# A change to a kernel

A Trainium2 kernel in Tile. Each change is traced through the code before it is run; then its result is given, and at the end why.

## The inputs

The reference program's inputs, by name, type and shape:

~~~text
L0_attn_x: float32 [4, 512, 256]
L0_attn_W_K: float32 [16, 128, 256]
L0_attn_W_Q: float32 [16, 128, 256]
L0_attn_W_V: float32 [16, 128, 256]
L0_attn_W_O: float32 [256, 2048]
L0_ffn_down_w: float32 [256, 128]
L0_ffn_down_b: float32 [128]
L0_ffn_up_w: float32 [128, 256]
L0_ffn_up_b: float32 [256]
L0_ffn_router_w: float32 [256, 8]
L0_ffn_router_b: float32 [8]
L0_ffn_shared_w1: float32 [128, 128]
L0_ffn_shared_b1: float32 [128]
L0_ffn_shared_w2: float32 [128, 128]
L0_ffn_shared_b2: float32 [128]
L0_ffn_core_w: float32 [256, 256]
L0_ffn_core_b: float32 [256]
L0_ffn_e0_w1: float32 [128, 128]
L0_ffn_e0_b1: float32 [128]
L0_ffn_e0_w2: float32 [128, 128]
L0_ffn_e0_b2: float32 [128]
L0_ffn_e1_w1: float32 [128, 256]
L0_ffn_e1_b1: float32 [256]
L0_ffn_e1_w2: float32 [256, 128]
L0_ffn_e1_b2: float32 [128]
L0_ffn_e2_w1: float32 [128, 384]
L0_ffn_e2_b1: float32 [384]
L0_ffn_e2_w2: float32 [384, 128]
L0_ffn_e2_b2: float32 [128]
L0_ffn_e3_w1: float32 [128, 512]
L0_ffn_e3_b1: float32 [512]
L0_ffn_e3_w2: float32 [512, 128]
L0_ffn_e3_b2: float32 [128]
L0_ffn_e4_w1: float32 [128, 128]
L0_ffn_e4_b1: float32 [128]
L0_ffn_e4_w2: float32 [128, 128]
L0_ffn_e4_b2: float32 [128]
L0_ffn_e5_w1: float32 [128, 256]
L0_ffn_e5_b1: float32 [256]
L0_ffn_e5_w2: float32 [256, 128]
L0_ffn_e5_b2: float32 [128]
L0_ffn_e6_w1: float32 [128, 384]
L0_ffn_e6_b1: float32 [384]
L0_ffn_e6_w2: float32 [384, 128]
L0_ffn_e6_b2: float32 [128]
L0_ffn_e7_w1: float32 [128, 512]
L0_ffn_e7_b1: float32 [512]
L0_ffn_e7_w2: float32 [512, 128]
L0_ffn_e7_b2: float32 [128]
L0_c: float32 [4, 256]
L0_wmod: float32 [256, 1536]
~~~

## The kernel

This version passes the check below. Parts that the changes do not touch are left out, as marked.

~~~python
from contextlib import ExitStack
from itertools import chain
import numpy as np
import concourse.bass as bass
import concourse.tile as tile
from concourse import mybir
from concourse.bass import ts
from concourse.masks import make_causal_mask, make_identity
from concourse._compat import with_exitstack
F32 = mybir.dt.float32
F32R = mybir.dt.float32r
I32 = mybir.dt.int32
AF = mybir.ActivationFunctionType
ALU = mybir.AluOpType
AX = mybir.AxisListType
PSUM = bass.MemoryType.PSUM
P = 128
B, S, D = 4, 512, 256
H, DH = 16, 128
NT = S // P
DC = D // P
HG = 4
NG = H // HG
L = 128
HID = (128, 256, 384, 512, 128, 256, 384, 512)
E = len(HID)
NCH = sum(HID) // P
COST_LAMBDA = 1e-07
LN_EPS = 1e-05
SCALE = 1.0 / DH**0.5
MASKED = -1e10
BIG = 3e38
ORDER = (3, 2, 0, 6, 4, 5, 1, 7)
PLACE = tuple(sum(HID[:e]) // P + c for e in ORDER for c in range(HID[e] // P))
def runs(blocks):
    out = []
    for x in blocks:
        if out and x == sum(out[-1]):
            out[-1][1] += 1
        else:
            out.append([x, 1])
    return out
N1, N2 = 0, NCH
UNITS = {
# ... lines 45 to 51 left out
DOWN_AT = (2 * NCH + 8) * P
C_B1, C_B2, C_DOWN = 0, NCH + 1, NCH + 1 + E + 1
C_END = C_DOWN + 1
R_ROUTER, R_COST, R_DESC = 2 * D, 2 * D + E, 2 * D + 2 * E
R_END = R_DESC + E
E_AT = (256, 0, 384, 768)
E_STEP = 384
E_END = 1280
R = 32
NB = P // R
PAIR_AT = (0, 4, 7, 9)
PAIRS = 10
X = PAIRS * R
X_LAST = PAIR_AT[NT - 1] * R
LAG = 3
FFN_LAG = 3
PLACES = 256
WARM = 14
FIRST_UNITS = (
# ... lines 71 to 76 left out
LOAD_AT = {
# ... lines 78 to 83 left out
ZERO_AT = 22
# ... lines 85 to 99 left out
):
    nc = tc.nc
    const = ctx.enter_context(tc.tile_pool(name="const", bufs=1))
    work = ctx.enter_context(tc.tile_pool(name="work", bufs=2))
    small = ctx.enter_context(tc.tile_pool(name="small", bufs=2))
    psum = ctx.enter_context(tc.tile_pool(name="psum", bufs=2, space=PSUM))
    dram = ctx.enter_context(tc.tile_pool(name="dram", bufs=1, space=bass.MemoryType.DRAM))
    def mm3(o, w, m, start: bool, stop: bool):
        (wh, wl), (mh, ml) = w, m
        nc.tensor.matmul(o, lhsT=wl, rhs=mh, start=start, stop=False)
        nc.tensor.matmul(o, lhsT=wh, rhs=ml, start=False, stop=False)
        nc.tensor.matmul(o, lhsT=wh, rhs=mh, start=False, stop=stop)
    def f32(a: bass.AP) -> bass.AP:
        return a.bitcast(F32)
    def rest(eng, lo, full, hi):
        return eng.tensor_tensor(lo, full, f32(hi), ALU.subtract)
    ctx.enter_context(tc.manual_schedule(engines={mybir.EngineType.PE}))
    xs = []
    for b in range(B):
        xs.append(const.tile([P, NT, D], F32, tag=f"x{b}", name=f"x{b}"))
    def load_x(b: int, pieces: int = 1):
        n = NT // pieces
        for i in range(pieces):
            r0 = b * S + i * n * P
            nc.sync.dma_start(
                xs[b][:, i * n : (i + 1) * n, :],
                x[r0 : r0 + n * P, :].rearrange("(t p) d -> p t d", p=P),
            )
    ct = const.tile([P, C_END], F32, tag="cols", name="cols")
    nc.scalar.dma_start(ct, cols)
    b1 = ct[:, C_B1:C_B2]
    cT = const.tile([P, DC, B], F32, tag="cT", name="cT")
# ... lines 132 to 134 left out
    def load_wm(n: int):
        for c in range(DC):
            tag = ("zh", "zl")[c]
            wm[n, c] = work.tile([P, 512], F32, tag=tag, name=f"wmod_{n}_{c}", bufs=3)
            nc.sync.dma_start(wm[n, c], wmod[ts(c, P), ts(n, 512)])
    def load_runs(to: bass.AP, src: list):
        at = 0
        for a in src:
            nc.sync.dma_start(to[:, at : at + a.shape[-1]], a)
            at += a.shape[-1]
    recent_dma: list = [None]
    def stage_unit(src, nm: str):
        st = work.tile([P, 512], F32, tag="stage", name=f"st_{nm}")
        recent_dma[0] = nc.sync.dma_start(st, src).ins
        return st
    def load_unit(src, nm: str, early: bool = False, by=nc.gpsimd):
        return part_unit(stage_unit(src, nm), nm, early, by)
    def part_unit(st, nm: str, early: bool, by=nc.gpsimd):
        u = const.tile([P, 2, 512], F32R, tag="wu", name=nm, bufs=10)
        hi, lo = u[:, 0], u[:, 1]
        if early:
            nc.scalar.copy(hi, st)
        else:
            nc.gpsimd.tensor_scalar(hi, st, 1.0, 1.0, ALU.mult, ALU.mult)
        if by is not None:
            rest(by, lo, st, hi)
        return hi, lo
    def part(u, at: int, n: int):
        return u[0][:, at : at + n], u[1][:, at : at + n]
    later: dict[int, list] = {}
# ... lines 165 to 168 left out
    def load_wf(u: str):
        wf_u[u] = const.tile([P, 8 * P], F32, tag="wu", name=f"wf_{u}", bufs=10)
        load_runs(wf_u[u], [wf[:, at * P : (at + n) * P] for at, n in runs(UNITS[u])])
# ... lines 172 to 181 left out
    def stage_first():
        if first_units:
            nm, i, n, place = first_units.pop(0)
            units, src = {"wqk": (wqk_u, wqk), "wv": (wv_u, wv), "wo": (wo_u, wo)}[nm]
            first_staged.append((n, place, units, i, f"{nm}{i}", stage_unit(src[i], f"{nm}{i}")))
    def part_first(n: int, place: int):
        while first_staged and first_staged[0][:2] == (n, place):
            _, _, units, i, nm, st = first_staged.pop(0)
            units[i] = part_unit(st, nm, True)
            stage_first()
    stage_first()
    rt = const.tile([P, R_END - R_ROUTER], F32, tag="rows", name="rows")
    nc.sync.dma_start(rt, rows[R_ROUTER:].partition_broadcast(P))
    router_w = const.tile([P, DC, E], F32, tag="router", name="router")
# ... lines 196 to 198 left out
    minus_half = const.tile([P, NT], F32, tag="minus_half", name="minus_half")
    nc.gpsimd.memset(minus_half, -0.5)
    ident = const.tile([P, P], F32, tag="ident", name="ident")
    make_identity(nc, ident)
    mask = const.tile([P, NT, P], F32, tag="mask", name="mask")
# ... lines 204 to 210 left out
    def keep_warm(n: int, tag: str):
        pw = psum.tile([P, P], F32, tag=tag, name=f"pw_{tag}", bufs=1)
        for _ in range(n):
            nc.tensor.matmul(pw, lhsT=zeros, rhs=zeros, start=True, stop=True)
    keep_warm(WARM, "av")
    sc_e = small.tile([P, DC, B], F32, bufs=1, tag="silu_e", name="sc_e")
    sc = small.tile([P, DC, B], F32, bufs=1, tag="silu", name="sc")
    def mod_w(c: int, f: int, n: int) -> bass.AP:
        return wm[f // 512, c][:, f % 512 : f % 512 + n]
    modT = const.tile([P, 8, B], F32, tag="modT", name="modT")
    def by_column(pt, f: int, at: int):
        for i in range(4):
            for c in range(DC):
                nc.tensor.matmul(
                    pt[:, at + i, :],
                    lhsT=mod_w(c, f + i % 2 * P + (i // 2) * (D if at == 0 else 3 * D), P),
                    rhs=sc[:, c, :],
                    start=(c == 0),
                    stop=(c == DC - 1),
                )
    def set_modulation(which: int, pt):
        m = modT[:, 4 * which : 4 * which + 4, :]
        nc.vector.tensor_copy(m[:, :2, :], pt[:, :2, :])
        nc.vector.tensor_scalar(m[:, 2:, :], pt[:, 2:4, :], 1.0, None, ALU.add)
    gates_d = dram.tile([B, 2, D], F32, tag="gates", name="gates_d")
    GATES = B * 2 * DC
    def second_modulation():
        pt = psum.tile([P, 8, B], F32, tag="pj", name="pt_mod_1", bufs=3)
# ... lines 239 to 241 left out
        sgn, mag, g = (
            small.tile([P, GATES], F32, bufs=1, tag=f"gate_{k}", name=f"g_{k}") for k in "smg"
# ... lines 244 to 252 left out
    def store_gates():
        pg = psum.tile([GATES, P], F32, tag="pj", name="pg", bufs=3)
        nc.tensor.transpose(pg, gates_at[0], ident)
        rows_g = work.tile([GATES, P], F32, tag="tmp", name="g_rows")
        nc.vector.tensor_copy(rows_g, pg)
        nc.sync.dma_start(gates_d.rearrange("b i (c p) -> (b i c) p", p=P), rows_g)
    def gate_rows(b: int, which: int):
        t = const.tile([P, D], F32, tag=f"gate{b}", name=f"gate_{b}_{which}")
        nc.sync.dma_start(t, gates_d[b, which].partition_broadcast(P))
        return t
    def normed(b: int, which: int):
        st = small.tile([P, NT, 6], F32, tag="st", name=f"st_{b}_{which}")
        mv = small.tile([P, NT, 2], F32, tag="mv", name=f"mv_{b}_{which}")
# ... lines 266 to 271 left out
        rstd = small.tile([P, NT], F32, tag="rstd", name=f"rstd_{b}_{which}")
        on_pool(nc.gpsimd.tensor_scalar, rstd, mv[:, :, 1], LN_EPS, 1.0, ALU.add, ALU.mult)
        on_pool(nc.gpsimd.tensor_tensor, rstd, rstd, minus_half, ALU.pow)
        for _ in range(2 if which else 5):
            yield
        xn = xns[b, which] = work.tile([P, DC, NT, P], F32, tag="xn", name=f"xn_{b}_{which}", bufs=1)
# ... lines 278 to 292 left out
    def modulated(b: int, which: int):
        xn = xns[b, which]
        if which:
            h2[b] = const.tile([P, DC, S], F32, tag=f"hTh{b}", name=f"h2_{b}")
        else:
            hi = const.tile([P, DC, S], F32R, tag=f"hTh{b}", name=f"hTh_{b}")
            lo = const.tile([P, DC, S], F32R, tag=f"hTl{b}", name=f"hTl_{b}")
            hT[b] = hi, lo
        whole = []
        def turn(c: int):
            ptr = psum.tile([P, S], F32, tag="pj", name=f"ptn_{b}_{which}_{c}", bufs=3)
            for t in range(NT):
                nc.tensor.transpose(ptr[:, ts(t, P)], xn[:, c, t, :], ident)
            whole.append(ptr)
        def scaled(c: int):
            ptr = whole[c]
            to = h2[b][:, c, :] if which else ptr
            scale = modT[:, 4 * which + 2 + c, b : b + 1]
            shift = modT[:, 4 * which + c, b : b + 1]
            if c:
                nc.scalar.activation(to, ptr, AF.Identity, bias=shift, scale=scale)
            else:
                nc.vector.tensor_scalar(to, ptr, scale, shift, ALU.mult, ALU.add)
        def parts(c: int):
            nc.scalar.copy(hi[:, c, :], whole[c])
            recent["turned"] = rest(nc.vector, lo[:, c, :], whole[c], hi[:, c, :]).ins
# ... lines 319 to 326 left out
    def all_of(f, *args):
        for _ in f(*args):
            pass
    def norm_batch(b: int, which: int):
        all_of(normed, b, which)
    def gate_attention(b: int):
        gate_a[b] = gate_rows(b, 0)
    def values(b: int, pr: int, u: int):
        hh, hl = hT[b]
        if u == 0:
            vs[b, pr] = (
                work.tile([P, NT - 1, 2 * DH], F32R, tag="vh", name=f"vh_{b}_{pr}", bufs=3),
                work.tile([P, NT - 1, 2 * DH], F32R, tag="vl", name=f"vl_{b}_{pr}", bufs=3),
                work.tile([P, 2 * DH], F32, tag="vf", name=f"vf_{b}_{pr}", bufs=3),
            )
        vh, vl, vf = vs[b, pr]
        pv = psum.tile([P, 2, 2 * DH], F32, tag="pj", name=f"pv_{b}_{pr}_{u}", bufs=3)
# ... lines 344 to 359 left out
    def project(b: int, h: int, w: int):
        hh, hl = hT[b]
        nm = "qk"[w]
        pp = psum.tile([P, S], F32, tag="pj", name=f"p{nm}_{b}_{h}", bufs=3)
# ... lines 364 to 372 left out
    def projected(b: int, h: int, w: int, pp):
        nm = "qk"[w]
        f = 0 if w else P
        first = work.tile([P, P], F32, tag=f"{nm}f", name=f"{nm}f_{b}_{h}")
        hi = work.tile([P, S - f], F32R, tag=f"{nm}h", name=f"{nm}h_{b}_{h}")
        lo = work.tile([P, S - f], F32R, tag=f"{nm}l", name=f"{nm}l_{b}_{h}")
        nc.scalar.copy(first, pp[:, :P])
        nc.scalar.copy(hi, pp[:, f:])
        rest(nc.vector, lo, pp[:, f:], hi)
        return first, hi, lo
    def weights(b: int, h: int, q, k):
        e = work.tile([P, E_END], F32, tag="e", name=f"e_{b}_{h}")
        nm = small.tile([P, NT], F32, tag="nmax", name=f"nmax_{b}_{h}", bufs=4)
        tot = small.tile([P, NT], F32, tag="tot", name=f"tot_{b}_{h}", bufs=4)
        inv = small.tile([P, NT], F32, tag="inv", name=f"inv_{b}_{h}", bufs=4)
        for t in range(NT):
            n = (t + 1) * P
            ps = psum.tile([P, S], F32, tag="sc", name=f"ps_{b}_{h}_{t}")
# ... lines 391 to 413 left out
    def turned(b: int, h: int, e):
        tb = work.tile([P, NB, X], F32, tag="T", name=f"T_{b}_{h}")
# ... lines 416 to 426 left out
        moved = dram.tile([NB, R, NB, X], F32, tag="moved", name=f"moved_{b}_{h}")
# ... lines 428 to 431 left out
        aT = work.tile([P, NB, X], F32, tag="aT", name=f"aT_{b}_{h}", bufs=3)
        recent["moved"] = nc.sync.dma_start(aT, moved.rearrange("i s a x -> (i s) a x")).ins
        return aT
    def parted(b: int, h: int, aT):
        hi = work.tile([P, NB, X_LAST], F32R, tag="aTh", name=f"aTh_{b}_{h}")
        full = aT[:, :, :X_LAST]
        nc.scalar.copy(hi, full)
        lo = full.bitcast(F32R)
        if last_heads:
            rest(nc.vector, lo, full, hi)
        else:
            rest(nc.gpsimd, lo, full, hi)
        return hi, lo, aT[:, :, X_LAST:]
    def mixed(b: int, h: int, aT):
# ... lines 446 to 448 left out
        pz = psum.tile([P, NB, NT, R], F32, tag="av", name=f"pz_{b}_{h}", bufs=1)
# ... lines 450 to 453 left out
        zh = work.tile([P, S], F32R, tag="zh", name=f"zh_{b}_{h}", bufs=3)
        zl = work.tile([P, S], F32R, tag="zl", name=f"zl_{b}_{h}", bufs=3)
# ... lines 456 to 467 left out
    def on_pool(f, *args):
        with ExitStack() as behind:
            for ins in pool_order:
                behind.enter_context(tc.issue_after(ins))
            done_last = f(*args).ins
        if in_order:
            pool_order[:] = [done_last]
    def pair(a: bass.AP) -> bass.AP:
        return a.unsqueeze(1).to_broadcast([P, 2, a.shape[-1]])
    outs: dict[tuple[int, int], list] = {}
    def project_out(b: int, h: int, z):
        g, j = h // HG, h % HG
        if j == 0:
            outs[b, g] = [
                psum.tile([P, 2, D], F32, tag=f"po{u}", name=f"po_{b}_{g}_{u}", bufs=1)
                for u in range(NT // 2)
            ]
        for u, po in enumerate(outs[b, g]):
# ... lines 486 to 494 left out
            if j == HG - 1:
                tmp = work.tile([P, 2, D], F32, tag="tmp", name=f"tmp_{b}_{g}_{u}")
# ... lines 497 to 503 left out
    def per_token(a: bass.AP) -> bass.AP:
        return a.unsqueeze(2).to_broadcast([P, NT, E])
    def per_tile(a: bass.AP, n: int = NT) -> bass.AP:
        return a.unsqueeze(1).to_broadcast([P, n, a.shape[-1]])
    dtok: dict[int, bass.AP] = {}
    logits: dict[int, bass.AP] = {}
    def down(b: int, also: str = ""):
        dtok[b] = work.tile(
# ... lines 512 to 517 left out
        lg = logits[b] = small.tile([P, NT, E], F32, tag="r_lg", name=f"r_lg_{b}{also}", bufs=2)
        for u in range(NT // 2):
            pd = psum.tile([P, 2, L + E], F32, tag="pj", name=f"pd_{b}_{u}{also}", bufs=3)
# ... lines 521 to 533 left out
    def route(b: int):
        def t2(nm):
            return small.tile([P, NT], F32, tag=f"r_{nm}", name=f"r_{nm}_{b}", bufs=2)
        def t3(nm):
            return small.tile([P, NT, E], F32, tag=f"r_{nm}", name=f"r_{nm}_{b}", bufs=2)
        lg, s = logits[b], t3("s")
        m, sm, f, g2 = (t2(nm) for nm in ("m", "sm", "f", "g2"))
        hot = hot2[b] = small.tile([P, 2, NT, E], F32, tag="hot", name=f"hot_{b}", bufs=2)
        g = gates2[b] = small.tile([P, 2, NT], F32, tag="g", name=f"g_{b}", bufs=B)
        g1 = g[:, 0]
        def top(to):
            nc.vector.tensor_reduce(m, lg, AX.X, ALU.max)
            nc.vector.tensor_tensor(lg, lg, per_token(m), ALU.subtract)
            yield
            nc.vector.scalar_tensor_tensor(s, lg, 0.0, per_tile(desc), op0=ALU.is_ge, op1=ALU.mult)
            nc.vector.tensor_reduce(f, s, AX.X, ALU.max)
            yield
            nc.vector.tensor_tensor(to, s, per_token(f), ALU.is_equal)
        def from_tanh(to, spare):
            nc.vector.tensor_scalar(spare, to, -1.0, 1.0, ALU.mult, ALU.add)
            nc.vector.reciprocal(spare, spare)
            yield
            nc.vector.scalar_tensor_tensor(to, to, 1.0, spare, op0=ALU.add, op1=ALU.mult)
# ... lines 557 to 563 left out
        mn = mine[b] = small.tile([P, NT, E], F32, tag="mine", name=f"mine_{b}", bufs=2)
# ... lines 565 to 584 left out
    tri = const.tile([P, P], F32, tag="tri", name="tri")
    one = const.tile([P, 1], F32, tag="one", name="one")
    ones = one.to_broadcast([P, P])
    over = const.tile([P, B], F32, tag="over", name="over")
    table = [dram.tile([E * S, L], F32, tag=f"table{b}", name=f"table{b}") for b in range(B)]
    given = [dram.tile([E * S, L], F32, tag=f"given{b}", name=f"given{b}") for b in range(B)]
    def order_constants():
# ... lines 592 to 602 left out
        pb = psum.tile([P, L], F32, tag="pj", name="pdb", bufs=3)
# ... lines 604 to 611 left out
    HALF = E * PLACES
    ZERO_ROWS = 6
# ... lines 614 to 627 left out
    def turn_hidden(b: int, to, also: str = ""):
        pt = psum.tile([P, S], F32, tag="pj", name=f"ptk_{b}{also}", bufs=3)
        for t in range(NT):
            nc.tensor.transpose(pt[:, ts(t, P)], dtok[b][:, t, :], ident)
        dF[b] = to
        nc.scalar.copy(to, pt)
    HIDDEN_TAG = ("vh", "vl")
    def hidden_tile(b: int):
        return work.tile([P, S], F32, tag=HIDDEN_TAG[b % 2], name=f"dF_{b}", bufs=3)
    def place(b: int):
        pp = psum.tile([P, NT, E], F32, tag="pj", name=f"pp_{b}", bufs=3)
# ... lines 639 to 649 left out
        pos = small.tile([P, NT, E], F32, tag="r_half", name=f"pos_{b}", bufs=2)
# ... lines 651 to 656 left out
        at = hot2[b]
        nc.vector.tensor_tensor(at, at, pos.unsqueeze(1).to_broadcast([P, 2, NT, E]), ALU.mult)
        yield
        at_sum = small.tile([P, 2, NT], F32, tag="at_sum", name=f"at_sum_{b}", bufs=2)
        nc.vector.tensor_reduce(at_sum, at, AX.X, ALU.add)
        places[b] = small.tile([P, 2 * NT], I32, tag="places", name=f"places_{b}", bufs=B)
        nc.vector.tensor_copy(places[b], at_sum.rearrange("p k t -> p (k t)"))
        most = small.tile([P, E], F32, tag="most", name=f"most_{b}", bufs=2)
# ... lines 665 to 668 left out
    def bring(b: int):
        brought: list = []
        for t in range(NT):
            if t and not in_order:
                yield
            for k in range(2):
# ... lines 675 to 692 left out
    def w1(i: int):
        return wf_u["first0" if i < 8 else "first1" if i < 16 else "mixed"][:, ts(i % 8, P)]
    def w2(i: int):
        u, at = ("second0", i) if i < 8 else ("second1", i - 8) if i < 16 else ("mixed", i - 12)
        return wf_u[u][:, ts(at, P)]
    cvec = const.tile([P, 1], F32, tag="cvec", name="cvec")
    CHUNKS = [(e, c, HID[e] // P) for e in ORDER for c in range(HID[e] // P)]
    rest_state: dict[str, bass.AP] = {}
    def constant():
        gb = rest_state["gb"] = small.tile([P, NCH], F32, tag="gb", name="gb", bufs=1)
        nc.scalar.activation(gb, b1[:, :NCH], AF.Gelu)
        total = rest_state["b2"] = small.tile([P, 1], F32, tag="b2s", name="b2s", bufs=1)
        nc.vector.tensor_reduce(total, ct[:, C_B2 : C_B2 + E], AX.X, ALU.add)
        nc.vector.scalar_tensor_tensor(
            total, ct[:, C_B2 + E : C_B2 + E + 1], 0.1, total, op0=ALU.mult, op1=ALU.add
        )
        w = wf_u["core"][:, 7 * P :]
        nc.vector.tensor_scalar(w, w, 0.1, None, ALU.mult)
    def idle_rows(half: int):
        if half == 0:
            rest_state["idle"] = work.tile([P, E, L], F32, tag="e", name="idle")
        pi = psum.tile([P, E // 2, L], F32, tag="pj", name=f"pi_{half}", bufs=3)
# ... lines 715 to 726 left out
    def idle_sum():
        row = work.tile([P, L], F32, tag="tmp", name="idle_row")
        nc.vector.tensor_reduce(
            row, rest_state["idle"].rearrange("p e l -> p l e"), AX.X, ALU.add
        )
        rest_state["row"] = row
    def idle_column():
        row = rest_state["row"]
        pc = psum.tile([P, 1], F32, tag="pj", name="pc", bufs=3)
        nc.tensor.matmul(pc, lhsT=row, rhs=ident[:, :1], start=True, stop=True)
        nc.vector.tensor_tensor(cvec, rest_state["b2"], pc, ALU.add)
    def output_bias():
        out_b = work.tile([P, 2, D], F32, tag="tmp", name="out_b")
        nc.sync.dma_start(
            out_b.rearrange("p k d -> p (k d)"), rows[:R_ROUTER].partition_broadcast(P)
        )
        obias = const.tile([P, D], F32, tag="mask", name="obias")
        nc.vector.tensor_tensor(obias, out_b[:, 0, :], out_b[:, 1, :], ALU.add)
        return obias
    class Experts:
        def __init__(self, b: int, first: int = 0):
            self.b, self.at = b, first
            self.nm = f"s{b}_{first}" if first else f"s{b}"
            self.got = {}
            self.ready = {}
        def rows(self, t: bass.AP, i: int):
            at = self.at * E + 2 * i * PLACES
            return t[at : at + 2 * PLACES, :]
        def get(self, i: int):
            tag = "stage" if self.b == 0 and i < 2 else "kh"
            got = self.got[i] = work.tile([P, 2 * PLACES], F32, tag=tag, name=f"got_{self.nm}_{i}")
            assert self.b in at_rows
            rows_t = self.rows(table[self.b], i)
            for a in range(NB):
                nc.sync.dma_start(
                    got[a * R : (a + 1) * R].rearrange("r (j l) -> r j l", l=R),
                    rows_t[:, a * R : (a + 1) * R].rearrange("(j r) l -> r j l", r=R),
                )
        def turn(self, i: int, by_gelu: bool = True):
            full = self.ready[i] = work.tile(
                [P, 2 * PLACES], F32, tag="kl", name=f"full_{self.nm}_{i}"
            )
            nc.vector.transpose(full, self.got[i])
            if self.b == 0 and by_gelu:
                nc.scalar.activation(full, full, AF.Gelu)
        def second(self, k: int, hid, acc):
            e, c, n = CHUNKS[k]
            i, half = divmod(ORDER.index(e), 2)
            tiles = PLACES // P
            for t in range(tiles):
                nc.tensor.matmul(
                    acc[:, half * PLACES + t * L :][:, :L],
                    lhsT=hid[:, ts(t, P)],
                    rhs=w2(k),
                    start=half == 0 and c == 0 and t == 0,
                    stop=half == 1 and c == n - 1 and t == tiles - 1,
                )
            if half == 0 or c < n - 1:
                return
            y = work.tile([P, 2, tiles, L], F32, tag="stage", name=f"y_{self.nm}_{i}")
            nc.vector.tensor_tensor(
                y,
                acc.rearrange("p (h t l) -> p h t l", h=2, l=L),
                rest_state["idle"][:, 2 * i : 2 * i + 2, :]
                .unsqueeze(2)
                .to_broadcast([P, 2, tiles, L]),
                ALU.subtract,
            )
            nc.sync.dma_start(
                self.rows(given[self.b], i).rearrange("(t p) l -> p t l", p=P),
                y.rearrange("p h t l -> p (h t) l"),
            )
    class Chunks:
        def __init__(self):
            self.at = 0
            self.accs = 0
            self.going = []
        def first(self, m, k: int, narrow: bool = False):
            e, c, n = CHUNKS[k]
            i, half = divmod(ORDER.index(e), 2)
            third = self.at % 3 == 2 and not narrow
            ph = psum.tile(
                [P, S],
# ... lines 810 to 814 left out
            nc.tensor.matmul(
                ph,
                lhsT=w1(k),
                rhs=m.ready[i][:, half * PLACES : (half + 1) * PLACES],
                start=True,
                stop=True,
            )
            hid = work.tile([P, PLACES], F32, tag=("qh", "ql")[self.at % 2], name=f"hid_{m.nm}_{k}")
# ... lines 823 to 825 left out
        def second(self):
            m, k, hid = self.going.pop(0)
            e, c, n = CHUNKS[k]
            if c == 0 and ORDER.index(e) % 2 == 0:
                tag = "pj" if self.accs == 0 else ACC[self.accs % 2]
                self.acc = psum.tile(
                    [P, S], F32, tag=tag, name=f"acc_{m.nm}_{e}", bufs=3 if tag == "pj" else 1
                )
                self.accs += 1
            m.second(k, hid, self.acc)
    ACC = ("po0", "po1")
    experts = [Experts(b) for b in range(B)]
    shared_act: dict[int, bass.AP] = {}
    def shared(b: int, also: str = ""):
        ph = psum.tile([P, S], F32, tag="pj", name=f"ph_shared_{b}{also}", bufs=3)
        nc.tensor.matmul(ph, lhsT=wf_u["core"][:, 6 * P : 7 * P], rhs=dF[b], start=True, stop=True)
        act = shared_act[b] = work.tile(
            [P, S], F32, tag="zl", name=f"act_shared_{b}{also}", bufs=3
        )
        nc.scalar.activation(act, ph, AF.Gelu, bias=b1[:, NCH:])
    def hidden_gelu(b: int):
        nc.scalar.activation(dF[b], dF[b], AF.Gelu)
    taken: dict[int, bass.AP] = {}
    def take(b: int, also: str = ""):
        y = taken[b] = work.tile([P, 2, NT, L], F32, tag="aT", name=f"taken_{b}{also}", bufs=3)
        for t in range(NT):
            for k in range(2):
                on_pool(
                    nc.gpsimd.indirect_dma_start,
                    y[:, k, t, :],
                    None,
                    given[b][:, :],
                    bass.IndirectOffsetOnAxis(ap=places[b][:, k * NT + t : k * NT + t + 1], axis=0),
                )
            yield
    def gated(b: int):
        y, g = taken[b], gates2[b]
        for t in range(NT):
            nc.scalar.activation(y[:, 0, t, :], y[:, 0, t, :], AF.Copy, scale=g[:, 0, t : t + 1])
            nc.vector.scalar_tensor_tensor(
                y[:, 0, t, :],
                y[:, 1, t, :],
                g[:, 1, t : t + 1],
                y[:, 0, t, :],
                op0=ALU.mult,
                op1=ALU.add,
            )
            yield
    sums: dict[int, bass.AP] = {}
    def combine(b: int, tiles=range(NT), also: str = ""):
        n = len(tiles) * P
        at = tiles[0] * P
        tag, bufs = ("sc", 2) if b else ("pj", 3)
        po = psum.tile([P, S], F32, tag=tag, name=f"po_sum_{b}_{at}{also}", bufs=bufs)[:, :n]
        nc.tensor.matmul(
            po,
            lhsT=wf_u["core"][:, 7 * P :],
            rhs=shared_act[b][:, at : at + n],
            start=True,
            stop=False,
        )
        for i, t in enumerate(tiles):
            nc.tensor.matmul(
                po[:, ts(i, P)],
                lhsT=taken[b][:, 0, t, :],
                rhs=ident,
                start=False,
                stop=i == len(tiles) - 1,
            )
        if at == 0:
            sums[b] = work.tile([P, S], F32, tag="T", name=f"sum_{b}{also}")
        nc.scalar.activation(sums[b][:, at : at + n], po, AF.Identity, bias=cvec)
    gx: dict[int, bass.AP] = {}
    def core_inputs(b: int):
        gx[b] = const.tile([P, DC, S], F32, tag=f"hTl{b}", name=f"gx_{b}")
        for c in range(DC):
            nc.scalar.activation(gx[b][:, c, :], h2[b][:, c, :], AF.Gelu)
            yield
    gate_b: dict[int, bass.AP] = {}
    def load_gate(b: int):
        gate_b[b] = gate_rows(b, 1)
    def gate_bias(b: int):
        gbias = work.tile([P, D], F32, tag="vf", name=f"gbias_{b}", bufs=3)
        on_pool(nc.gpsimd.tensor_tensor, gbias, rest_state["obias"], gate_b[b], ALU.mult)
        yield
        for u in range(NT // 2):
            xu = xs[b][:, 2 * u : 2 * u + 2, :]
            on_pool(nc.gpsimd.tensor_tensor, xu, xu, pair(gbias), ALU.add)
            yield
    pys: dict[tuple[int, int], bass.AP] = {}
    def core(b: int, u: int, also: str = ""):
        py = pys[b, u] = psum.tile([P, 2, D], F32, tag="pj", name=f"py_{b}_{u}{also}", bufs=3)
        for t in range(2):
            for c in range(DC):
                nc.tensor.matmul(
                    py[:, t, :],
                    lhsT=gx[b][:, c, ts(2 * u + t, P)],
                    rhs=wf_u["core"][:, c * D : (c + 1) * D],
                    start=c == 0 and t == 0,
                    stop=False,
                )
    def up(b: int, u: int, last: bool = False, also: str = ""):
        py = pys[b, u]
        y = work.tile([P, 2, D], F32, tag="tmp", name=f"y_{b}_{u}{also}")
        xu = xs[b][:, 2 * u : 2 * u + 2, :]
        r0 = b * S + 2 * u * P
        for t in range(2):
            nc.tensor.matmul(
                py[:, t, :],
                lhsT=sums[b][:, ts(2 * u + t, P)],
                rhs=wf_u["core"][:, 4 * P : 6 * P],
                start=False,
                stop=t == 1,
            )
        if not last:
            nc.vector.tensor_tensor(y, py, pair(gate_b[b]), ALU.mult)
            if also or b == 0:
                on_pool(nc.gpsimd.tensor_tensor, y, y, xu, ALU.add)
            else:
                nc.vector.tensor_tensor(y, y, xu, ALU.add)
            stores.append((out[r0 : r0 + 2 * P, :].rearrange("(t p) d -> p t d", p=P), y))
            return
        for t in range(2):
            nc.vector.tensor_tensor(y[:, t, :], py[:, t, :], gate_b[b], ALU.mult)
            nc.vector.tensor_tensor(y[:, t, :], y[:, t, :], xu[:, t, :], ALU.add)
            nc.sync.dma_start(out[r0 + t * P : r0 + (t + 1) * P, :], y[:, t, :])
    stores: list = []
    def store():
        for to, y in stores:
            nc.sync.dma_start(to, y)
        stores.clear()
    def second_norm(b: int):
        yield from normed(b, 1)
        yield
        yield from modulated(b, 1)
        yield
        yield
        yield from tokens(b)
    def tokens(b: int):
        yield from down(b)
        yield from to_experts(b)
        for _ in range(4):
            yield
        yield from to_rows(b)
    routing: dict = {}
    def to_experts(b: int):
        routing[b] = route(b)
        for at in routing[b]:
            if at == "mine":
                return
            yield
    def to_rows(b: int):
        nc.scalar.activation(dtok[b], dtok[b], AF.Gelu)
        moves = chain(place(b), bring(b))
        while next(moves, "end") != "end" or next(routing[b], "end") != "end":
            yield
    def turned_late(b: int):
        turn_hidden(b, hidden_tile(b))
    def all_ffn():
        row = Chunks()
        running: list = []
        def begin(g, every: int = 1):
            running.append((g, every, at))
        def later_do(f, *args):
            def g():
                f(*args)
                yield
            return g()
        at = 0
        PLAN: dict[int, list] = {}
        def plan(n: int, f, *args):
            PLAN.setdefault(n, []).append((f, args))
        plan(2, lambda: begin(second_norm(2)))
        plan(2, lambda: begin(to_rows(1)))
        plan(1, idle_rows, 0)
        plan(8, idle_rows, 1)
        plan(10, idle_sum)
        plan(16, idle_column)
        plan(56, lambda: missing.append(load_flag()))
        plan(6, lambda: rest_state.update(obias=output_bias()))
        for b, n in ((0, 9), (1, 20), (2, 38), (3, 50)):
            if b == 0:
                plan(n - 3, hidden_gelu, b)
            else:
                plan(n - 6, turned_late, b)
            plan(n, shared, b)
        plan(18, lambda: begin(second_norm(3)))
        for b, n in ((0, 15), (1, 26), (2, 42), (3, 54)):
            plan(n, lambda b=b: begin(core_inputs(b), 3))
        for b, n in ((0, 14), (1, 14), (2, 47), (3, 62)):
            plan(n - 4, load_gate, b)
            plan(n, lambda b=b: begin(gate_bias(b), 2))
        for b, n in ((0, 29), (1, 49), (2, 69)):
            plan(n, lambda b=b: begin(take(b), 2))
            plan(n + 10, lambda b=b: begin(gated(b)))
            if b < 1:
                plan(n + 12, core, b, 0)
                plan(n + 13, core, b, 1)
                plan(n + 15, combine, b)
                plan(n + 17, up, b, 0)
                plan(n + 18, up, b, 1)
                plan(n + 25, store)
        groups = [(m, i) for m in experts for i in range(E // 2)]
        firsts = []
        for g, (m, i) in enumerate(groups):
            k0 = next(k for k, (e, _, _) in enumerate(CHUNKS) if ORDER.index(e) == 2 * i)
            firsts.append(m.b * NCH + k0)
        turns = [max(n - 4, firsts[g - 1] if g else 0) for g, n in enumerate(firsts)]
        for g, (m, i) in enumerate(groups):
            if g >= 2:
                plan(max(firsts[g] - 9, turns[g - 2] + 1), m.get, i)
            if g >= 1:
                plan(turns[g], m.turn, i)
        for m in experts:
            for k in range(NCH):
                row.first(m, k, at < 10)
                if len(row.going) > FFN_LAG:
                    row.second()
                for f, args in PLAN.pop(at, ()):
                    f(*args)
                for r in list(running):
                    g, every, since = r
                    if (at - since) % every == 0 and next(g, r) is r:
                        running.remove(r)
                at += 1
# ... lines 1051 to 1053 left out
        for g, *_ in running:
            all_of(lambda g=g: g)
        all_of(take, 3)
        core(1, 0)
        core(1, 1)
        combine(1)
        combine(2)
        for b in (1, 2):
            if b == 2:
                core(b, 0)
                core(b, 1)
            up(b, 0)
            up(b, 1)
            store()
        core(3, 0)
        core(3, 1)
        weighed = gated(3)
        next(weighed)
        next(weighed)
        combine(3, range(2))
        up(3, 0, True)
        next(weighed)
        next(weighed)
        combine(3, range(2, NT))
        up(3, 1, True)
        yield
    missing: list = []
    def load_flag():
        flags = small.tile([P, 1], F32, tag="flags", name="flags", bufs=1)
        flag = small.tile([P, 1], I32, tag="flag", name="flag", bufs=1)
        nc.vector.tensor_reduce(flags, over, AX.X, ALU.max)
        nc.vector.tensor_scalar(flags, flags, float(PLACES), 1.0, ALU.is_gt, ALU.mult)
        nc.vector.tensor_copy(flag, flags)
        return nc.values_load(flag[P - 1 :, :1], min_val=0, max_val=1)
    def left_over():
        zeros = work.tile([P, 3, L], F32, tag="tmp", name="zeros")
        nc.vector.memset(zeros, 0.0)
        for b in range(B):
            for at in range(0, HALF // P, ZERO_ROWS):
                clear(table[b], at, 1, zeros)
            all_of(down, b, "_all")
            nc.scalar.activation(dtok[b], dtok[b], AF.Gelu)
            all_of(bring, b)
            turn_hidden(b, work.tile([P, S], F32, tag="vh", name=f"dF_{b}_all", bufs=3), "_all")
            shared(b, "_all")
            row = Chunks()
            row.accs = 1
            m = Experts(b, PLACES)
            for k in range(NCH):
                i, half = divmod(ORDER.index(CHUNKS[k][0]), 2)
                if i not in m.ready:
                    m.get(i)
                    m.turn(i, False)
                row.first(m, k)
                row.second()
            all_of(take, b, "_all")
            all_of(gated, b)
            for u in range(NT // 2):
                core(b, u, "_all")
            combine(b, also="_all")
            for u in range(NT // 2):
                up(b, u, also="_all")
            store()
    def start():
        nc.scalar.activation(sc_e, cT, AF.Exp, scale=-1.0)
        x0 = xs[0]
        st = small.tile([P, NT, 6], F32, tag="st", name="st_0_0")
        mv = small.tile([P, NT, 2], F32, tag="mv", name="mv_0_0")
        rstd = small.tile([P, NT], F32, tag="rstd", name="rstd_0_0")
        for two in (slice(0, 2), slice(2, NT)):
            for t in range(two.start, two.stop):
                nc.vector.bn_stats(st[:, t, :], x0[:, t, :])
            for t in range(two.start, two.stop):
                nc.vector.bn_aggr(mv[:, t, :], st[:, t, :])
            nc.gpsimd.tensor_scalar(rstd[:, two], mv[:, two, 1], LN_EPS, 1.0, ALU.add, ALU.mult)
            nc.gpsimd.tensor_tensor(rstd[:, two], rstd[:, two], minus_half[:, two], ALU.pow)
        nc.vector.tensor_scalar(sc_e, sc_e, 1.0, None, ALU.add)
        nc.vector.reciprocal(sc_e, sc_e)
        nc.vector.tensor_mul(sc, cT, sc_e)
        pt = psum.tile([P, 4, B], F32, tag="po1", name="pt_mod_0", bufs=1)
        by_column(pt, 0, 0)
        wqk_u[0] = part_unit(st_qk, "wqk0", True, None)
        xn = work.tile([P, NT, D], F32, tag="xn", name="xn_0_0", bufs=1)
        def norm(t: int):
            return nc.vector.tensor_scalar(
                xn[:, t, :], x0[:, t, :], mv[:, t, 0:1], rstd[:, t : t + 1], ALU.subtract, ALU.mult
            )
        norm(0)
        norm(1)
        shift = small.tile([P, 1], F32, tag="shift", name="shift_0_0", bufs=1)
        nc.vector.scalar_tensor_tensor(
            shift, mv[:, 3, 0:1], -1.0, rstd[:, 3:], op0=ALU.mult, op1=ALU.mult
        )
        last = norm(2)
# ... lines 1148 to 1150 left out
        with tc.issue_after(last.ins):
            wv_u[0] = part_unit(st_v, "wv0", False)
        hh, hl = hT[0] = tuple(
            const.tile([P, DC, S], F32R, tag=f"hT{k}0", name=f"hT{k}_0_0") for k in "hl"
        )
        ptr = [psum.tile([P, S], F32, tag="pj", name=f"ptn_0_0_{c}", bufs=3) for c in range(DC)]
# ... lines 1157 to 1160 left out
        for c in range(DC):
            scale, shift = modT[:, 2 + c, 0:1], modT[:, c, 0:1]
            nc.scalar.activation(hh[:, c, :], ptr[c], AF.Identity, bias=shift, scale=scale)
            full = psum.tile([P, S], F32, tag="sc", name=f"full_0_0_{c}")
            nc.vector.tensor_scalar(full, ptr[c], scale, shift, ALU.mult, ALU.add)
            recent["norm"] = rest(nc.vector, hl[:, c, :], full, hh[:, c, :]).ins
        wqk_u[1] = part_unit(st_qk1, "wqk1", True)
        pps = [
            psum.tile([P, S], F32, tag=tag, name=f"p{nm}_0_0", bufs=bufs)
            for nm, tag, bufs in (("q", "pj", 3), ("k", "po0", 1))
        ]
        wh, wl = wqk_u[0]
        for c in range(DC):
            for w, pp in enumerate(pps):
                at = slice((DC * w + c) * DH, (DC * w + c + 1) * DH)
                nc.tensor.matmul(pp, lhsT=wl[:, at], rhs=hh[:, c, :], start=c == 0, stop=False)
                nc.tensor.matmul(pp, lhsT=wh[:, at], rhs=hh[:, c, :], start=False, stop=False)
        for c in range(DC):
            for w, pp in enumerate(pps):
                at = slice((DC * w + c) * DH, (DC * w + c + 1) * DH)
                nc.tensor.matmul(
                    pp, lhsT=wh[:, at], rhs=hl[:, c, :], start=False, stop=c == DC - 1
                )
        return [projected(0, 0, w, pp) for w, pp in enumerate(pps)]
# ... lines 1185 to 1190 left out
    N = len(order)
    waiting = []
    done = []
    begun_norms = []
    def modulate(b: int, which: int):
        m = modulated(b, which)
        next(m)
        begun_norms.append(m)
    def end_norm():
        for m in begun_norms:
            next(m)
        begun_norms.clear()
# ... lines 1203 to 1215 left out
    def down_and_route(b: int):
        all_of(down, b)
        if b == 0:
            all_of(to_experts, b)
            all_of(lambda: routing[b])
    def place_early(b: int):
        all_of(place, b)
        sending[b] = bring(b)
        next(sending[b])
    sending: dict = {}
    def send_more(b: int):
        next(sending[b])
        if b not in dF:
            turned_late(b)
    def send_rest(b: int):
        all_of(lambda: sending[b])
    def part_one(k: int):
        b, h, aT = waiting[k]
        waiting[k] = b, h, parted(b, h, aT)
    ctx.enter_context(tc.issue_after(recent["norm"]))
    dr = const.tile([P, DC, L + E], F32, tag="dr", name="dr")
    dbias = const.tile([P, L], F32, tag="dbias", name="dbias")
    rbias = const.tile([P, E], F32, tag="rbias", name="rbias")
    first_place = const.tile([P, E], F32, tag="first_place", name="first_place")
    desc = const.tile([P, E], F32, tag="desc", name="desc")
    def router_parts():
        with tc.issue_after(recent["moved"]):
            for c in range(DC):
                nc.sync.dma_start(dr[:, c, :L], wf[:, DOWN_AT + c * L : DOWN_AT + (c + 1) * L])
        rt3 = rt.rearrange("p (k e) -> p k e", e=E)
        biases = small.tile([P, 2, E], F32, tag="biases", name="biases", bufs=1)
        for i, e in enumerate(ORDER):
            nc.vector.tensor_copy(dr[:, :, L + i : L + i + 1], router_w[:, :, e : e + 1])
            nc.vector.tensor_copy(biases[:, :, i : i + 1], rt3[:, :2, e : e + 1])
            nc.vector.tensor_copy(desc[:, i : i + 1], rt3[:, 2, e : e + 1])
            nc.gpsimd.memset(first_place[:, i : i + 1], float(i * PLACES))
        nc.vector.tensor_tensor(rbias, biases[:, 0], biases[:, 1], ALU.subtract)
# ... lines 1253 to 1265 left out
    def units_of(n: int) -> list:
        if n >= N:
            return []
        b, h = order[n]
        out = []
        if b == B - 1 and h + HG < H:
            out.append(("wqk", h + HG))
            if h % 2 == 0:
                out.append(("wv", (h + HG) // 2))
        if b == 0 and h >= HG and h % 2 == 0:
            out.append(("wo", h // 2))
        return out
    def beside_head(n: int, b: int, h: int, least, exp, by_sum):
# ... lines 1279 to 1284 left out
        with ExitStack() as behind:
            for i in (least, exp, by_sum) if n <= 2 * HG else ():
                behind.enter_context(tc.issue_after(i))
            part_first(n, 0)
            for f, *args in later.pop(n, ()):
                f(*args)
    for n, (b, h) in enumerate(order):
# ... lines 1292 to 1295 left out
        beside_head(n, b, h, *second)
        if nb is not None:
            q = project(nb, nh, 0)
        next(scores)
        if nb is not None:
            k = project(nb, nh, 1)
        end_norm()
        e, _, exp, by_sum = next(scores)
# ... lines 1304 to 1306 left out
        if h % 2 == 0:
            values(b, h // 2, 1)
        elif nb is not None:
            values(nb, nh // 2, 0)
        if n == N - 2:
            last_heads.append(True)
        if done:
            finish(n, *done.pop())
        if len(waiting) == LAG:
            db, dh, aT = waiting.pop(0)
            done.append((db, dh, mixed(db, dh, aT)))
        with ExitStack() as after:
            if n < HG * (B - 1) and h == 2:
                after.enter_context(tc.issue_after(recent["turned"]))
            waiting.append((b, h, turned(b, h, e)))
        with tc.issue_after(by_sum), tc.issue_after(exp):
            for units, i, nm, st in staged_units:
                units[i] = part_unit(st, nm, True)
        if n == N - 1:
            experts[0].get(0)
# ... lines 1327 to 1344 left out
    )
    in_order.append(True)
    with tc.issue_after(recent["z"]), tc.issue_after(recent["zl"]):
        experts[0].turn(0)
# ... lines 1349 to 1352 left out
    n = N
    going = True
    while going:
        if done:
            finish(n, *done.pop())
        end_norm()
        if waiting:
            db, dh, aT = waiting.pop(0)
            done.append((db, dh, mixed(db, dh, aT)))
        for i in range(3 if n - N <= 2 else 5):
            going = next(steps, True) is None
# ... lines 1364 to 1370 left out
def kernel(**inputs):
# ... lines 1372 to 1374 left out
    def chunked(w):
        return w.reshape(-1, P, w.shape[1]).transpose(1, 0, 2).reshape(P, -1)
    def heads(w):
        return w.reshape(H, DH, DC, P).transpose(0, 3, 2, 1)
# ... lines 1379 to 1424 left out
    for name, v in packed.items():
        v = np.ascontiguousarray(v)
        arrays[f"in_{name}"] = v
        args.append(
            nc.dram_tensor(
# ... lines 1430 to 1432 left out
    args.append(nc.dram_tensor("out_0", (B * S, D), F32, kind="ExternalOutput").ap())
# ... lines 1434 to 1438 left out
~~~

## The check

Each version is built for the chip and then run in the instruction-level simulator with its race detector on. The run must end, and the outputs must be finite and agree with the reference within bounds. A version can fail by a data race, a semaphore race, a deadlock, NaN or inf, wrong values, a read of memory that it has not written, or a refusal by the build. The simulator fills memory that was never written with NaN and refuses most reads of bytes that still belong to an earlier tile. Tile gives a tile its slot at its first write; tiles of one tag take their slots in the order in which the code first writes them, while other ready work may be reordered; a deadlock over slots is found when the kernel is built.

## Change 1, to the kernel above

~~~diff
--- before.py
+++ after.py
@@ -913,7 +913,7 @@
             on_pool(nc.gpsimd.tensor_tensor, xu, xu, pair(gbias), ALU.add)
             yield
     pys: dict[tuple[int, int], bass.AP] = {}
-    def core(b: int, u: int, also: str = ""):
+    def core(b: int, u: int, also: str = "", done: bool = False):
         py = pys[b, u] = psum.tile([P, 2, D], F32, tag="pj", name=f"py_{b}_{u}{also}", bufs=3)
         for t in range(2):
             for c in range(DC):
@@ -922,10 +922,20 @@
                     lhsT=gx[b][:, c, ts(2 * u + t, P)],
                     rhs=wf_u["core"][:, c * D : (c + 1) * D],
                     start=c == 0 and t == 0,
-                    stop=False,
+                    stop=done and c == DC - 1 and t == 1,
                 )
+    def core_part(b: int, u: int):
+        core(b, u, done=True)
+        py = pys.pop((b, u))
+        part = work.tile([P, 2, D], F32, tag="tmp", name=f"part_{b}_{u}")
+        xu = xs[b][:, 2 * u : 2 * u + 2, :]
+        nc.vector.tensor_tensor(part, py, pair(gate_b[b]), ALU.mult)
+        nc.vector.tensor_tensor(xu, xu, part, ALU.add)
     def up(b: int, u: int, last: bool = False, also: str = ""):
-        py = pys[b, u]
+        alone = (b, u) not in pys
+        if alone:
+            pys[b, u] = psum.tile([P, 2, D], F32, tag="pj", name=f"pu_{b}_{u}{also}", bufs=3)
+        py = pys.pop((b, u))
         y = work.tile([P, 2, D], F32, tag="tmp", name=f"y_{b}_{u}{also}")
         xu = xs[b][:, 2 * u : 2 * u + 2, :]
         r0 = b * S + 2 * u * P
@@ -934,7 +944,7 @@
                 py[:, t, :],
                 lhsT=sums[b][:, ts(2 * u + t, P)],
                 rhs=wf_u["core"][:, 4 * P : 6 * P],
-                start=False,
+                start=alone and t == 0,
                 stop=t == 1,
             )
         if not last:
@@ -1010,7 +1020,7 @@
                 plan(n - 6, turned_late, b)
             plan(n, shared, b)
         plan(18, lambda: begin(second_norm(3)))
-        for b, n in ((0, 15), (1, 26), (2, 42), (3, 54)):
+        for b, n in ((0, 15), (1, 22), (2, 42), (3, 54)):
             plan(n, lambda b=b: begin(core_inputs(b), 3))
         for b, n in ((0, 14), (1, 14), (2, 47), (3, 62)):
             plan(n - 4, load_gate, b)
@@ -1019,12 +1029,13 @@
             plan(n, lambda b=b: begin(take(b), 2))
             plan(n + 10, lambda b=b: begin(gated(b)))
             if b < 1:
-                plan(n + 12, core, b, 0)
-                plan(n + 13, core, b, 1)
                 plan(n + 15, combine, b)
                 plan(n + 17, up, b, 0)
                 plan(n + 18, up, b, 1)
                 plan(n + 25, store)
+        for b, n in ((0, 28), (1, 34), (2, 58)):
+            plan(n, core_part, b, 0)
+            plan(n + 3, core_part, b, 1)
         groups = [(m, i) for m in experts for i in range(E // 2)]
         firsts = []
         for g, (m, i) in enumerate(groups):
@@ -1054,14 +1065,9 @@
         for g, *_ in running:
             all_of(lambda g=g: g)
         all_of(take, 3)
-        core(1, 0)
-        core(1, 1)
         combine(1)
         combine(2)
         for b in (1, 2):
-            if b == 2:
-                core(b, 0)
-                core(b, 1)
             up(b, 0)
             up(b, 1)
             store()
@@ -1108,8 +1114,9 @@
                 row.second()
             all_of(take, b, "_all")
             all_of(gated, b)
-            for u in range(NT // 2):
-                core(b, u, "_all")
+            if b == B - 1:
+                for u in range(NT // 2):
+                    core(b, u, "_all")
             combine(b, also="_all")
             for u in range(NT // 2):
                 up(b, u, also="_all")
~~~

### Trace

1. The hunks in order.
 - `core` gains `done`, which alters only the `stop` flag of the last matmul.
 - New `core_part(b, u)` runs `core` and pops `py` (PSUM tag `pj`, 3 bufs). It writes `part` (work tag `tmp`, 2 bufs), then updates `xs[b]` in place.
 - `up` takes `py` from `pys` if present. Otherwise it makes a new `pj` tile `pu_...` and sets `start` on t == 0.
 - `core_inputs(1)` moves from 26 to 22 (tag `hTl1`).
 - The planned `core(0, ·)` at 41 and 42 goes. `core_part` is planned at 28/31 (b=0), 34/37 (b=1) and 58/61 (b=2).
 - The tail loses `core` for b = 1 and 2.
 - `left_over` calls `core` only for b == 3.

2. Arithmetic. Before, the output was `(core + up)*gate + xu`, with `xu` equal to x plus the gate bias. Now `xu` becomes `xu + core*gate`, and `up` adds `up*gate`. The sum is the same apart from fp32 rounding. For b=3, `core(3,0)` and `core(3,1)` still fill `pys`, so `alone` is False, `start` is False and the accumulation continues as before.

3. Is each core part added exactly once? In the main run b=0, 1, 2 each get u=0 and u=1 once. In `left_over`, `pys` has no entry for b < 3, since both `core_part` and `up` pop. So `up` is alone and adds onto an `xs[b]` that already holds the core part. For b=3, `xs[3]` never got a core part; the main `up(3, ·, True)` popped its entries, and `core(3, u, "_all")` recomputes them. `up` writes only `y`, never `xu`. Had the new code not popped, the stale entry would have defeated `alone`; `py = pys.pop((b, u))` closes this.

4. PSUM flags. `[P, 2, D]` F32 is 2·256·4 = 2048 bytes, one bank.
 - In `core` with DC=2: (t,c) = (0,0) starts and clears the bank's written bits. (0,1) adds. (1,0) finds clear bits and overwrites. (1,1) adds and stops.
 - In a lone `up`: t=0 has `start=True` and overwrites the first half; t=1 has `start=False`, and its bits were cleared by t=0, so it overwrites and stops.
 The Trainium skill's PSUM page states that first_mm clears the whole 2 KiB bank on the written quadrants and that a later matmul overwrites where the bit is clear. No byte of either tile is read without having been written.

5. Are the inputs of `core_part` traced before it? NCH is 2560/128 = 20, so `at` runs 0 to 79.
 - b=0: `core_inputs(0)` begins at 15 with step 3, so c=0 at 15 and c=1 at 18. `load_gate` is at 10. `gate_bias(0)` runs at 14, 16 and 18. `core_part` at 28 and 31 follows all of these.
 - b=1: `core_inputs(1)` runs at 22 and 25, `gate_bias(1)` at 14, 16, 18; `core_part` at 34 and 37.
 - b=2: `core_inputs(2)` at 42 and 45, `load_gate` at 43, `gate_bias(2)` at 47, 49, 51; `core_part` at 58 and 61.
 `PLAN` entries run before the running generators at the same `at`, but every margin is at least seven steps. `wf_u["core"]` is already read by `shared(0)` at 9. No name is missing.

6. Does moving `core_inputs(1)` to 22 read `h2[1]` too early? `to_rows(1)` begins at 2 and uses `dtok[1]`, which `down` fills; by the sequence in `second_norm`, `modulated(1, 1)` comes before `down`. The generator for batch 1 lies in left-out lines, but `plan(2, lambda: begin(to_rows(1)))` places it before step 2. The `hTl1` slot was the low half of batch 1's hT, whose heads are finished well before the final experts phase.

7. Ordering on `xs[b]`. Writers are GpSimd in `gate_bias`, then VectorE in `core_part`; the reader is GpSimd or VectorE in `up`. These are ordinary tile accesses, so each cross-engine edge is generated. Even where other ready work is reordered, read-after-write on `xu` holds. The in-place `tensor_tensor(xu, xu, part)` has out and in0 with one identical pattern. Both SBUF inputs start at partition 0, so the quadrant hazard does not apply. `part = py * gate` has one PSUM input only, as the PSUM rule demands.

8. Can `tmp` (2 slots) deadlock? By trace: `out_b` at 6, `idle_row` from 10 to its reader at 16, `part` at 28, 31, 34, 37, `y_0_0` and `y_0_1` at 46 and 47, stored at 54, then `part_2_0` at 58 and `part_2_1` at 61. The two y tiles fill both slots from 46 to 54, and no part falls between. `part_2_0` waits for the store of `y_0_0`, already traced. In the tail, `store()` follows each pair. `project_out` also uses `tmp`, but the closing head iterations cover about the first dozen steps, if the left-out step there yields per chunk; either way its consumers do not wait on `part`.

9. Can PE, kept in program order, stall on `pj`? At 28 the PE needs a slot for `py_0_0`. Holders can be the `ptr` tiles of `second_norm(3)`, a `pd` or a `pp`. Each is released by a ScalarE or VectorE instruction. `ptr` needs `modT` and the `hTh3` slot, both supplied by earlier work. A hidden `ph`, on `av` or `sc`, needs a `hid` slot: four slots exist, and `hid` k waits on second k−4, which PE issued before first k. So no release needs a later PE instruction on these lines. `py_0_0` itself is released by the multiply, needing `gate_b` and a `tmp` slot, both supplied by earlier work.

10. Does the GpSimd chain close a cycle? `part_2_0` and `part_2_1` stay until the adds to `xu`, which wait for `gate_bias(2)` at 49 and 51 respectively. `on_pool` may put its add at 51 behind `take(1)` at 49, which reads `given[1]`. Batch 1's chunks are 20 to 39, with the last second at about 42, before 58 on PE. The chain points backwards only.

11. What did the removed blocks hold? `core(0, ·)` at 41 held two `pj` slots through `combine(0)` at 44; now `combine(0)` has more room. `up(0,0)` at 46 takes a fresh `pj` slot after `combine(0)`, reading `sums[0]`. In the tail, `combine(1)` and `combine(2)` use `sc`; `up(1,·)` and `up(2,·)` take `pj` one by one, each freed by its multiply. `core(3,·)` then takes two, as before.

12. In `left_over`, `zeros` keeps one `tmp` slot, leaving one for `y`. `y_b_1` waits for `y_b_0`'s store, which is traced after `up(b,1)`. That DMA depends only on `y_b_0`, and no `nc.sync` DMA traced before it waits on `y_b_1`, so it may go first; PE's matmul into its `pj` tile is not blocked by it. The change adds no `part` there. Lone `up` needs fewer live `pj` tiles than before.

13. Space: no new tag, and every shape equals its tag's existing use.

14. Weighing. No fault was found. The riskiest new access is the t=1 half of a lone `up`, closed by `start=alone and t == 0`, and the double-add risk in `left_over`, closed by the pops and `if b == B - 1`. What remains uncertain is slot order on `pj` and `tmp` in left-out lines. The forecast is a pass.

Verdict before the run: it passes the check (chance of passing: 84 in 100).

### Result

The version passed the check. It also gave the right result on a Trainium2 chip.

## Why change 1 passed

A near version deadlocked:

~~~text
DeadlockException: Deadlock detected!
Tile pu_1_1_9941 (needed by I-9943, InstMatmult from kernel.py::943) is waiting for a slot of tag 'pj' of pool 'psum' (bufs=3); all of that tag's slots are held by pu_0_0_9485, pu_0_1_9499, pu_1_0_9935.
If the tiles on a line above must be live at the same time, raise bufs= for their tag or give some of them another tag.
  line 1441, in kernel: with tile.TileContext(nc, schedule_with_timeline_sim=True) as tc:
~~~

From that version to this one:

~~~diff
--- before.py
+++ after.py
@@ -936,5 +936,5 @@
         if alone:
             pys[b, u] = psum.tile([P, 2, D], F32, tag="pj", name=f"pu_{b}_{u}{also}", bufs=3)
-        py = pys[b, u]
+        py = pys.pop((b, u))
         y = work.tile([P, 2, D], F32, tag="tmp", name=f"y_{b}_{u}{also}")
         xu = xs[b][:, 2 * u : 2 * u + 2, :]
~~~

The weak place is the life of a lone `up` tile. `pj` has three slots, and a tile holds its slot until its last access. In the main run `up` for b = 0, 1, 2 finds no entry, so it makes a `pu_...` tile, stores it in `pys` and takes it out again with `py = pys.pop((b, u))`. Its last access is then the multiply by `gate_b`. In `left_over` the entry is missing again, so `alone` is True and a fresh tile starts a fresh sum.

With `py = pys[b, u]` the entry stays. `left_over` no longer calls `core` for b < 3, so there `alone` would be False, and its matmuls and multiply would use the main run's tile. `pu_0_0`, `pu_0_1` and `pu_1_0` are thus wanted until `left_over`, which is traced after the main run. The message names these three as holders and `pu_1_1` as the tile without a slot. PE is in program order, so `left_over`'s matmuls cannot pass the blocked one.

In the kernel before the change `up` also read `pys[b, u]` without a pop, but there `core(b, u, "_all")` replaced the entry for every b before `up` ran.

The rule, a tile keeps its slot until its last traced use, comes from the message and the code. The near version has no chip run.

The trace in hindsight. The forecast was right. Step 3 decided it: it saw that the pops keep `alone` True in `left_over`, though it took the danger to be `alone` being defeated and did not follow that to the slots. Steps 9, 11 and 12 counted `pj` without asking what a kept entry would do. Step 8 guessed how far the closing head iterations reach, and step 6 inferred from left-out lines when batch 1's `h2` is written. The build and run settle the slot doubts on `pj` and `tmp` for this version.

To carry over. When a PSUM tile is kept in a Python dictionary and a change removes the call that used to replace its entry, check every later lookup, the fallback path included: a stale entry extends the old tile's life and holds its slot.
